# A change to a kernel

A Trainium2 kernel in Tile. Each change is traced through the code before it is run; then its result is given, and at the end why.

## The inputs

The reference program's inputs, by name, type and shape:

~~~text
x: float32 [1250, 768]
src: int32 [20000]
dst: int32 [20000]
L0_gnn_norm_g: float32 [768]
L0_gnn_norm_b: float32 [768]
L0_gnn_W1: float32 [768, 768]
L0_gnn_a_src1: float32 [4, 192]
L0_gnn_a_dst1: float32 [4, 192]
L0_gnn_b1: float32 [768]
L0_gnn_W2: float32 [768, 192]
L0_gnn_a_src2: float32 [2, 96]
L0_gnn_a_dst2: float32 [2, 96]
L0_gnn_b2: float32 [192]
L0_gnn_Wu: float32 [960, 768]
L0_gnn_bu: float32 [768]
L0_mix_w_qkv: float32 [768, 2304]
L0_mix_w_proj: float32 [768, 768]
L0_mix_b_proj: float32 [768]
L0_ffn_router_w: float32 [768, 8]
L0_ffn_w_gate: float32 [8, 768, 768]
L0_ffn_w_up: float32 [8, 768, 768]
L0_ffn_w_down: float32 [8, 768, 768]
L0_ffn_ws_gate: float32 [768, 384]
L0_ffn_ws_up: float32 [768, 384]
L0_ffn_ws_down: float32 [384, 768]
L0_ffn_sg_w: float32 [768, 1]
L0_ffn_sg_b: float32 [1]
~~~

## The kernel

This version passes the check below. Parts that the changes do not touch are left out, as marked.

~~~python
from contextlib import ExitStack
import concourse.bass as bass
import concourse.tile as tile
from concourse import mybir
from concourse.masks import make_identity
from concourse._compat import with_exitstack
F32 = mybir.dt.float32
F16 = mybir.dt.float16
BF16 = mybir.dt.bfloat16
I8 = mybir.dt.int8
I16 = mybir.dt.int16
I32 = mybir.dt.int32
# ... lines 13 to 15 left out
PSUM = bass.MemoryType.PSUM
P = 128
TP = 125
NT = 10
N = TP * NT
D = 768
KD = D // P
HALF = D // 2
CHUNKS = [(0, 375), (375, 375), (750, 500)]
EPS = 1e-5
SLOPE = 0.2
H1, C1 = 4, 192
H2, C2 = 2, 96
NH, HD = 12, 64
NPAIR = NH // 2
NE, HID, HS = 8, 768, 384
# ... lines 32 to 34 left out
PART = 64
NPART = P // PART
NBLK = -(-((NE - 2) * NPART - 2 * (-N // PART)) // NPART)
NSURE = -(-(2 * N + NE * PART // 2) // P)
NSLOT = NBLK * P
CO = H2 * (C2 + 1) + 2 * H2
CG = CO + 2
TINY = 2.0 ** -64
def part_bcast(ap, parts, n):
    return bass.AP(tensor=ap.tensor, offset=ap.offset, ap=[[0, parts], [1, n]])
@with_exitstack
def gps_block(ctx: ExitStack, tc: tile.TileContext, x, src, dst, norm_g, norm_b, W1, a_src1, a_dst1, b1,
              W2, a_src2, a_dst2, b2, Wu, bu, w_qkv, w_proj, b_proj, router_w, w_gate, w_up, w_down,
              ws_gate, ws_up, ws_down, sg_w, sg_b, out):
    nc = tc.nc
    const = ctx.enter_context(tc.tile_pool(name="const", bufs=1, reuse_waits="tile"))
    big = ctx.enter_context(tc.tile_pool(name="big", bufs=1, reuse_waits="tile"))
    dram = ctx.enter_context(tc.tile_pool(name="slots", bufs=1, space=bass.MemoryType.DRAM))
    xd = dram.tile([N, D], F32, name="xd")
    who = dram.tile([NSLOT, 2], I32, name="who")
    ys = dram.tile([2 * N, D], F32, name="ys")
    xd_t = xd.rearrange("(t p) d -> t p d", p=TP)
    who_b = who.rearrange("(b p) o -> b (p o)", p=P)
    who_p = who.rearrange("(b p) o -> p b o", p=P)
    ys_t = ys.rearrange("(r t p) d -> t p r d", r=2, p=TP)
    acc = big.tile([TP, NT, D], F32, name="acc")
    x_t = x.rearrange("(t p) d -> p t d", p=TP)
    ident = const.tile([P, P], F32, name="ident")
    make_identity(nc, ident)
    pair_mask = const.tile([P, P], F32, name="pair_mask")
    nc.vector.memset(pair_mask, 0.0)
    nc.vector.memset(pair_mask[0:HD, 0:HD], 1.0)
    nc.vector.memset(pair_mask[HD:P, HD:P], 1.0)
    sgb = const.tile([TP, 1], F32, name="sgb")
    b1w2 = const.tile([TP, CO], F32, name="b1w2")
    ctx_g = ExitStack()
    h1pool = ExitStack()
    h1p = h1pool.enter_context(tc.tile_pool(name="h1p", bufs=1, side="right", reuse_waits="tile"))
    G = h1p.tile([TP, NT, H1, CG], F32, name="G")
    s1 = h1p.tile([TP, NT, 2, H1], F32, name="s1")
    edpool = ExitStack()
    edp = edpool.enter_context(tc.tile_pool(name="edges", bufs=1, side="right", reuse_waits="tile"))
# ... lines 77 to 79 left out
                   allow_small_or_imprecise_dtypes=True)
    ident16 = edp.tile([TP, TP], F16, name="ident16")
    nc.gpsimd.tensor_copy(ident16, ident[:TP, :TP])
    lo = edp.tile([TP, ECH], F32, name="lo")
    lo16 = edp.tile([TP, ECH], F16, name="lo16")
    key = edp.tile([TP, ECH], F32, name="key")
# ... lines 86 to 92 stand in the diff
        r, q, y = (s[:, i, :] for i in range(3))
        nc.scalar.activation(r, ve, AF.Sqrt)
        nc.vector.reciprocal(y, r)
        nc.vector.tensor_mul(q, y, y)
        nc.vector.tensor_mul(q, q, ve)
        nc.vector.tensor_scalar(q, q, -0.5, 1.5, op0=ALU.mult, op1=ALU.add)
        nc.vector.tensor_mul(r, q, y)
        return r
    def moments(pool, srcs, name):
        n = len(srcs)
        mv = pool.tile([TP, n, 2], F32, name=f"{name}_mv", tag=f"mv{n}")
        for i, a in enumerate(srcs):
            st = pool.tile([TP, 2, 6], F32, name=f"{name}_st", tag="ln_st", bufs=4)
            for s in range(2):
                nc.vector.bn_stats(st[:, s, :], a[:, s * HALF:(s + 1) * HALF])
            nc.vector.bn_aggr(mv[:, i, :], st)
        ve = pool.tile([TP, n], F32, name=f"{name}_ve", tag=f"ve{n}")
        nc.vector.tensor_scalar(ve, mv[:, :, 1], EPS, None, op0=ALU.add)
        return mv, rsqrt(pool, ve, n, name)
    tokp = ExitStack()
    p1w_ = tokp.enter_context(tc.tile_pool(name="tokw", bufs=2, side="right", reuse_waits="tile"))
    def norm(t0):
        mv, r = moments(p1w_, [acc[:, t, :] for t in range(t0, t0 + 2)], f"ln1_{t0}")
        ve2 = p1w_.tile([TP, 2], F32, name="ve2")
        nc.vector.tensor_mul(ve2, r, r)
        nc.vector.tensor_mul(ve2, ve2, mv[:, :, 1])
        nc.vector.tensor_scalar(ve2, ve2, EPS, None, op0=ALU.add)
        return mv, r, rsqrt(p1w_, ve2, 2, f"ln2_{t0}")
    with tc.tile_pool(name="ph1", bufs=1, reuse_waits="tile") as p1, tc.tile_pool(name="ph1w", bufs=2, reuse_waits="tile") as p1w, \
            tc.tile_pool(name="ph1ps", bufs=2, space=PSUM, reuse_waits="tile") as ps:
        w2 = p1.tile([C2, 2 * H1, H2 * C2], F32, name="w2")
        nc.sync.dma_start(w2, W2.rearrange("(k p) f -> p k f", p=C2))
        w1_t = W1.rearrange("(k p) f -> p k f", p=P)
        wub = p1.tile([C2, H2, D], F32, name="wub0")
        w1s, w1d = [], []
        for k0 in range(0, KD, 2):
# ... lines 129 to 156 left out
        def turned(rows, n, w, name):
            pt = ps.tile([P, 4, P], F32, name=f"p_{name}", tag="tr")
# ... lines 159 to 178 left out
        for k in range(KD):
            wt = p1w.tile([C2, 2 * H1, P], F32, name="wt")
            for j0 in range(0, 2 * H1, 4):
                pt = ps.tile([P, 4, P], F32, name="p_w1", tag="tr")
# ... lines 183 to 207 left out
        pb2 = ps.tile([TP, 2, 512], F32, name="pb2", tag="mm", bufs=3)
        for s in range(2):
            half = slice(s * HALF, (s + 1) * HALF)
            nc.tensor.matmul(pb2[:, s, :HALF], ones[:2, :], br[:, half], start=True, stop=False)
            for h in range(H2):
                nc.tensor.matmul(pb2[:, s, :HALF], bc[:, 24 + h:25 + h].to_broadcast([C2, TP]), wub[:, h, half], start=False,
                                 stop=(h == H2 - 1))
        nc.scalar.copy(bias, pb2[:, :, :HALF])
        pb3 = ps.tile([TP, 2, 512], F32, name="pb3", tag="mm", bufs=3)
        for j in range(2 * H1):
            nc.tensor.matmul(pb3[:, 0, :CO], bc[:, j:j + 1].to_broadcast([C2, TP]), w2x[:, j, :CO], start=(j == 0), stop=(j == 2 * H1 - 1))
        nc.scalar.copy(b1w2, pb3[:, 0, :CO])
        for h in range(H2):
            o = h * (C2 + 1) + C2
            nc.gpsimd.memset(b1w2[:, o:o + 1], 1.0)
        ahead = norm(0)
# ... lines 224 to 227 left out
        for i, cols in enumerate((src_f, dst_f)):
            pe = ps.tile([P, 4, P], F32, name="pe", tag="tr")
            for j in range(2):
                nc.tensor.transpose(pe[:TP, j, :ECH // 2], ends_f[:, i, j * TP:(j + 1) * TP],
                                    ident[:ECH // 2, :ECH // 2])
            nc.vector.tensor_copy(cols.rearrange("p (r j) -> p j r", j=2), pe[:TP, 0:2, :ECH // 2])
        hi = p1.tile([TP, ECH], F32, name="hi")
        nc.vector.tensor_scalar(hi, src_f, float(TP), None, op0=ALU.is_ge)
        for m in range(2, HT):
            nc.vector.scalar_tensor_tensor(hi, src_f, float(m * TP), hi, op0=ALU.is_ge, op1=ALU.add)
        nc.vector.scalar_tensor_tensor(lo, hi, -float(TP), src_f, op0=ALU.mult, op1=ALU.add)
        nc.vector.tensor_copy(lo16, lo)
        nc.vector.scalar_tensor_tensor(key, dst_f, float(HT), hi, op0=ALU.mult, op1=ALU.add)
        base = p1.tile([TP, ECH], F32, name="base")
        nc.gpsimd.iota(base, pattern=[[TP * HT, ECH // 16], [8 * HT, 16]], base=-22 * HT, channel_multiplier=0,
                       allow_small_or_imprecise_dtypes=True)
# ... lines 244 to 253 stand in the diff
        nc.sync.dma_start(wkv0[:, :, j, :], kv_t[:, :, j + 1, 0:2 * P])
    with tc.tile_pool(name="cnt", bufs=1, reuse_waits="tile") as cp, \
            tc.tile_pool(name="tokps", bufs=2, space=PSUM, reuse_waits="tile") as ps, \
            tc.tile_pool(name="cntps", bufs=3, space=PSUM, reuse_waits="tile") as pcp:
        nobody = cp.tile([NBLK, P, 2], I32, name="nobody")
        nc.gpsimd.iota(nobody, pattern=[[0, P], [2 * N, 2]], base=0, channel_multiplier=0)
        nc.sync.dma_start(who_b, nobody.rearrange("b p o -> b (p o)"))
        off = cp.tile([TP, ECH], F32, name="off")
        nc.vector.tensor_scalar(off, rel, 0.0, None, op0=ALU.is_lt)
        nc.vector.scalar_tensor_tensor(off, rel, float(CW * HT), off, op0=ALU.is_ge, op1=ALU.add)
        offs = cp.tile([TP, 2], F32, name="offs")
        nc.vector.tensor_reduce(offs[:, 0:1], off, axis=AX.X, op=ALU.add)
        nc.vector.memset(offs[:, 1:2], 1.0)
        po = ps.tile([P, 4, P], F32, name="po", tag="tr")
        nc.tensor.matmul(po[0:1, 0, 0:1], offs[:, 0:1], offs[:, 1:2], start=True, stop=True)
        off_i = cp.tile([1, 1], I32, name="off_i")
        nc.vector.tensor_copy(off_i, po[0:1, 0, 0:1])
        NB = N // CB
        BC = CB * HT
        firsts = [c // 16 * TP + c % 16 * 8 - 22 for c in range(ECH)]
        reach = [range(max(f, 0) // CB, (min(f + CW, N) - 1) // CB + 1) for f in firsts]
        wide = [cp.tile([TP, 2 * BC], F16, name=f"wide{i}") for i in range(6)]
        for w in wide:
            nc.gpsimd.memset(w[:, BC:], 0.0)
        def counted(b, pc):
            nc.scalar.copy(cntT[:, :, b * CB:(b + 1) * CB], pc[:, :BC].rearrange("p (d h) -> p h d", h=HT))
# ... lines 280 to 282 left out
        def there(t):
            tok = slice(t * TP, (t + 1) * TP)
            nc.vector.tensor_tensor(cntT[:, t, tok], cntT[:, t, tok], ident[:TP, :TP], ALU.add)
            c16 = c16s[t % 2]
            nc.scalar.copy(c16, cntT[:, :, tok])
            for s0 in range(0, NT, 5):
                pt = ps.tile([P, 8, P], F16, name="ptc", tag="tr")
                for i in range(5):
                    nc.tensor.transpose(pt[:TP, i, :TP], c16[:, s0 + i, :], ident16)
                nc.vector.tensor_scalar(absent[:, t, s0 * TP:(s0 + 5) * TP].rearrange("p (s q) -> p s q", s=5),
                                        pt[:TP, 0:5, :TP], 0.0, -1.0, op0=ALU.is_equal, op1=ALU.mult)
        c16s = [cp.tile([TP, NT, TP], F16, name=f"c16_{i}") for i in range(2)]
# ... lines 295 to 307 left out
                        open_[b] = pcp.tile([TP, 512], F32, name="pc")
# ... lines 309 to 317 left out
        for t0 in range(0, NT, 2):
            ts = range(t0, t0 + 2)
            mv, r, r2 = ahead
            if t0 + 2 < NT:
                ahead = norm(t0 + 2)
            for i, t in enumerate(ts):
                tok = slice(t * TP, (t + 1) * TP)
# ... lines 325 to 327 left out
                for k0 in range(0, KD, 3):
                    pt = ps.tile([P, 4, P], F32, name="pt", tag="tr")
# ... lines 330 to 343 left out
        for _ in parts:
# ... lines 345 to 352 left out
                pcs = [pcp.tile([TP, 512], F32, name="pc") for _ in bs]
# ... lines 354 to 363 left out
    p3 = ctx_g.enter_context(tc.tile_pool(name="gat", bufs=1, reuse_waits="tile"))
    pmx = ctx_g.enter_context(tc.tile_pool(name="gatmax", bufs=2, reuse_waits="tile"))
    ps_m = ctx_g.enter_context(tc.tile_pool(name="gatps", bufs=2, space=PSUM, reuse_waits="tile"))
    W = N // 2
    NH2 = NT // 2
    SPLIT = [(0, W // 2), (W // 2, W - W // 2)]
    def rows(cols, n, name, scale=1.0):
        r = p3.tile([8, N], F32, name=name, tag="rows")
        for j, (c0, cw) in enumerate(CHUNKS):
            pt = ps_m.tile([P, 512], F32, name="m_row", tag="m")
# ... lines 374 to 388 left out
        def tile(self, h, dt):
            junk = pmx.tile([TP, N], BF16, name="junk", bufs=1)
            nc.vector.tensor_tensor_reduce(out=junk, in0=self.ssb, in1=absent[:, dt, :], scale=1.0,
                                           scalar=-3.0e38, op0=ALU.add, op1=ALU.max,
                                           accum_out=self.mx[:, dt, h:h + 1])
# ... lines 394 to 405 left out
    with tc.tile_pool(name="ph2", bufs=1, reuse_waits="tile") as p2:
# ... lines 407 to 416 left out
        with tc.tile_pool(name="kvw", bufs=2, side="right", reuse_waits="tile") as p2w, tc.tile_pool(name="kvps", bufs=2, space=PSUM, reuse_waits="tile") as ps:
# ... lines 418 to 421 left out
            for pr in range(0, NPAIR, 2):
# ... lines 423 to 429 left out
                for t in range(NT):
                    tok = slice(t * TP, (t + 1) * TP)
# ... lines 432 to 451 left out
        with tc.tile_pool(name="qw", bufs=2, reuse_waits="tile") as p2w, tc.tile_pool(name="qps", bufs=2, space=PSUM, reuse_waits="tile") as ps:
            for t0, qt in ((0, 4), (4, 4), (8, 2)):
                qw = qt * TP
                tok = slice(t0 * TP, t0 * TP + qw)
                at = early.tile([P, KD, 2, 2 * P], F32, name="at", tag="early").rearrange("p k j f -> p k (j f)")
# ... lines 457 to 470 left out
                for i in range(qt):
                    pu = ps.tile([TP, 2, 512], F32, name="pu2", bufs=1)
# ... lines 473 to 476 left out
                    av = acc[:, t0 + i, :].rearrange("p (s d) -> p s d", s=2)
                    nc.vector.tensor_add(av, pu[:, :, :HALF], av)
    def attend(pw, ss, ss02, rrow, H, begin, step, finish, fill=lambda half: None):
        for half in range(2):
            for h in range(H):
                r = pmx.tile([TP, 2, W], F32, name="r", tag="ssb")
                nc.gpsimd.dma_start(r, bass.AP(tensor=rrow.tensor, offset=rrow.offset + h * N + half * W,
                                             ap=[[0, TP], [H * N, 2], [1, W]]))
                sums = begin()
                for st in range(NT):
                    ea = pw.tile([TP, W], F32, name="ea", bufs=2)
                    nc.scalar.activation(ea, r[:, 0, :], AF.Exp, bias=ss[:, st, h:h + 1])
                    eb = pw.tile([TP, W], F32, name="eb", bufs=2)
                    nc.scalar.activation(eb, r[:, 1, :], AF.Exp, bias=ss02[:, st, h:h + 1])
                    nc.vector.tensor_max(ea, ea, eb)
                    u = pw.tile([TP, W], F32, name="u", bufs=3)
                    nc.vector.scalar_tensor_tensor(u, ea, 1.0, cntT[:, st, half * W:(half + 1) * W],
                                                   op0=ALU.min, op1=ALU.mult)
                    step(sums, st, h, u)
                    fill(half)
                finish(sums, half, h)
    wu0 = early.tile([P, KD, 2, 2 * P], F32, name="wu0", tag="early").rearrange("p k j f -> p k (j f)")[:, :, :HALF]
    wu_t = Wu[0:D, :].rearrange("(k p) f -> p k f", p=P)
    nc.sync.dma_start(wu0, wu_t[:, :, :HALF])
    with tc.tile_pool(name="h2p", bufs=1, reuse_waits="tile") as hp, tc.tile_pool(name="gatw", bufs=2, reuse_waits="tile") as pw:
        h2 = hp.tile([TP, NT, CO], F32, name="h2")
        with tc.tile_pool(name="g1ps", bufs=NH2, space=PSUM, reuse_waits="tile") as ps_a:
            def step1(pa, st, h, u):
                for i in range(NH2):
                    nc.tensor.matmul(pa[i][:, :CO + 1], u[:, i * TP:(i + 1) * TP], G[:, st, h, :CO + 1],
                                     start=(st == 0), stop=(st == NT - 1))
            def finish1(pa, half, h):
                for i in range(NH2):
                    t = half * NH2 + i
                    rd = pw.tile([TP, 1], F32, name="rd")
                    nc.vector.reciprocal(rd, pa[i][:, CO:CO + 1])
                    nc.vector.scalar_tensor_tensor(h2[:, t, :], pa[i][:, :CO], rd, b1w2 if h == 0 else h2[:, t, :],
                                                   op0=ALU.mult, op1=ALU.add)
# ... lines 515 to 521 stand in the diff
            wus = [wu0, wp2.tile([P, KD, HALF], F32, name="wu1")]
            nc.sync.dma_start(wus[1], wu_t[:, :, HALF:])
            wub = wp2.tile([C2 + 1, H2, D + 1], F32, name="wub")
            nc.sync.dma_start(wub[:C2, :, :D], Wu[D:D + H2 * C2, :].rearrange("(k p) f -> p k f", p=C2))
# ... lines 526 to 542 stand in the diff
                    next(parts, None)
            def step2(pa, st, h, u):
                for i, (c0, cw) in enumerate(SPLIT):
                    nc.tensor.matmul(pa[:C2 + 1, i, :cw], h2[:, st, h * (C2 + 1):(h + 1) * (C2 + 1)],
                                     u[:, c0:c0 + cw], start=(st == 0), stop=(st == NT - 1))
            def finish2(pa, half, h):
                numT = pw.tile([C2 + 1, W], F32, name="numT")
                for i, (c0, cw) in enumerate(SPLIT):
                    nc.scalar.copy(numT[:, c0:c0 + cw], pa[:C2 + 1, i, :cw])
                for i in range(NH2):
                    t = half * NH2 + i
                    rd = pw.tile([TP, 1], F32, name="rd")
                    for s, w in ((1, HALF + 1), (0, HALF)):
                        pm = ps_f.tile([P, 512], F32, name="pm")
                        nc.tensor.matmul(pm[:TP, :w], numT[:, i * TP:(i + 1) * TP],
                                         wub[:, h, s * HALF:s * HALF + w], start=True, stop=True)
                        if s == 1:
                            nc.vector.reciprocal(rd, pm[:TP, HALF:HALF + 1])
                        av = acc[:, t, s * HALF:(s + 1) * HALF]
                        nc.vector.scalar_tensor_tensor(av, pm[:TP, :HALF], rd, av, op0=ALU.mult, op1=ALU.add)
            o = H2 * (C2 + 1)
            second = Largest("g2", h2[:, :, o:o + H2], h2[:, :, o + H2:o + 2 * H2], H2)
            for h in range(H2):
                second.head(h)
                for t in range(NT):
                    second.tile(h, t)
# ... lines 569 to 606 stand in the diff
                                base=0, pattern=[[1, TP]], channel_multiplier=-1)
        steps = pw.tile([TP, NE, -(-N // PART)], F32, name="steps", bufs=1)
        nc.gpsimd.iota(steps, pattern=[[0, NE], [PART, -(-N // PART)]], base=0, channel_multiplier=0,
                       allow_small_or_imprecise_dtypes=True)
        jb = pw.tile([TP, NBLK * NPART, NE], F32, name="jb", bufs=1)
        nc.gpsimd.iota(jb, pattern=[[1, NBLK * NPART], [0, NE]], base=0, channel_multiplier=0,
                       allow_small_or_imprecise_dtypes=True)
        odd = pw.tile([TP, -(-NBLK // 2), 2], F32, name="odd", bufs=1)
        nc.gpsimd.iota(odd, pattern=[[0, -(-NBLK // 2)], [1, 2]], base=0, channel_multiplier=0,
                       allow_small_or_imprecise_dtypes=True)
        rev = pw.tile([TP, NT, NE], F32, name="rev", bufs=1)
        nc.gpsimd.iota(rev, pattern=[[0, NT], [-1, NE]], base=NE, channel_multiplier=0,
                       allow_small_or_imprecise_dtypes=True)
# ... lines 620 to 643 stand in the diff
        pb = pw.tile(S3, F32, name="r_p", bufs=1)
        nc.vector.tensor_sub(pb, lg[:, :, 0:NE], mx[:, :, None].to_broadcast(S3))
        nc.scalar.activation(pb, pb, AF.Exp)
        nc.vector.tensor_reduce(mx, pb, axis=AX.X, op=ALU.add)
        nc.vector.reciprocal(mx, mx)
        nc.vector.tensor_mul(pb, pb, mx[:, :, None].to_broadcast(S3))
        top, hot = [], []
        for r in range(2):
            m = pw.tile([TP, NT], F32, name=f"r_m{r}", bufs=1)
            nc.vector.tensor_reduce(m, pb, axis=AX.X, op=ALU.max)
            o = pw.tile(S3, F32, name=f"r_o{r}", bufs=1)
            nc.vector.tensor_tensor(o, pb, m[:, :, None].to_broadcast(S3), ALU.is_equal)
            nc.vector.tensor_mul(o, o, rev)
            f = pw.tile([TP, NT], F32, name=f"r_f{r}", bufs=1)
            nc.vector.tensor_reduce(f, o, axis=AX.X, op=ALU.max)
            nc.vector.tensor_tensor(o, rev, f[:, :, None].to_broadcast(S3), ALU.is_equal)
            if r == 0:
                nc.vector.scalar_tensor_tensor(pb, o, -2.0, pb, op0=ALU.mult, op1=ALU.add)
            top.append(m)
# ... lines 663 to 669 stand in the diff
        nc.vector.memset(seen[:, 0, :], 0.0)
        for t in range(NT):
            nc.vector.tensor_add(seen[:, t + 1, :], pc[:, 1, t, :], seen[:, t, :])
        cmp = pw.tile([TP, NE, -(-N // PART)], F32, name="cmp", bufs=1)
        nc.vector.tensor_tensor(cmp, seen[:, NT, :, None].to_broadcast([TP, NE, -(-N // PART)]), steps, ALU.is_gt)
        nb = pw.tile([TP, NE], F32, name="nb", bufs=1)
        nc.vector.tensor_reduce(nb, cmp, axis=AX.X, op=ALU.add)
        nc.vector.tensor_scalar(nb, nb, float(NPART), None, op0=ALU.max)
        sb = pw.tile([TP, NE + 1], F32, name="sb", bufs=1)
        nc.vector.memset(sb[:, 0:1], 0.0)
        for e in range(NE):
            nc.vector.tensor_add(sb[:, e + 1:e + 2], sb[:, e:e + 1], nb[:, e:e + 1])
        first = pw.tile(S3, F32, name="first", bufs=1)
        nc.vector.scalar_tensor_tensor(first, sb[:, None, 0:NE].to_broadcast(S3), float(PART), seen[:, 0:NT, :],
                                       op0=ALU.mult, op1=ALU.add)
        nc.vector.tensor_add(first, first, pc[:, 0])
        at = pw.tile([TP, 2, NT], F32, name="at", bufs=1)
        for r in range(2):
            pick = pw.tile(S3, F32, name="pick")
            nc.vector.tensor_mul(pick, hot[r], first)
            nc.vector.tensor_reduce(at[:, r, :], pick, axis=AX.X, op=ALU.add)
        nc.vector.tensor_copy(slot, at)
        puts = []
        for t in range(NT):
            for r in range(2):
                put = nc.gpsimd.indirect_dma_start(
                    out=who, out_offset=bass.IndirectOffsetOnAxis(ap=slot[:, r, t:t + 1], axis=0),
# ... lines 697 to 699 left out
                puts.append(put)
        get = nc.sync.dma_start(ids, who_p)
# ... lines 702 to 704 left out
        ends = pw.tile([TP, NBLK * NPART, NE], F32, name="ends", bufs=1)
        nc.vector.tensor_tensor(ends, jb, sb[:, None, 1:NE + 1].to_broadcast([TP, NBLK * NPART, NE]), ALU.is_ge)
        pe = pw.tile([TP, NBLK, NPART], F32, name="pe", bufs=1)
        nc.vector.tensor_reduce(pe, ends.rearrange("p (b i) e -> p b i e", i=NPART), axis=AX.X, op=ALU.add)
        nc.vector.tensor_scalar(pe, pe, float(NE - 1), None, op0=ALU.min)
        be = pw.tile([TP, NBLK + 1], F32, name="be", bufs=1)
        nc.vector.tensor_copy(be[:, 0:NBLK], pe[:, :, NPART - 1])
        nc.vector.tensor_copy(be[:, NBLK:NBLK + 1], sb[:, NE:NE + 1])
        nc.vector.tensor_copy(blk, be)
        nc.vector.tensor_tensor(pe, pe, be[:, 0:NBLK, None].to_broadcast([TP, NBLK, NPART]), ALU.is_equal)
        nc.vector.tensor_tensor(pe, pe, odd.rearrange("p b i -> p (b i)")[:, 0:NBLK, None].to_broadcast([TP, NBLK, NPART]),
                                ALU.is_equal)
        nc.vector.tensor_copy(place, pe)
        den = pw.tile([TP, NT], F32, name="r_den", bufs=1)
        nc.vector.tensor_add(den, top[0], top[1])
        nc.vector.reciprocal(den, den)
        nc.scalar.activation(al, lg[:, :, NE], AF.Sigmoid, bias=sgb)
        rest = pw.tile([TP, NT], F32, name="rest", bufs=1)
        nc.vector.tensor_scalar(rest, al, -1.0, 1.0, op0=ALU.mult, op1=ALU.add)
        nc.vector.tensor_mul(den, den, rest)
        for r in range(2):
            nc.vector.tensor_mul(g2[:, :, r], top[r], den)
        for c0, cw in CHUNKS:
            for f in range(nh):
                pg = sps.tile([P, 512], F32, name="pg")
# ... lines 730 to 742 stand in the diff
    with tc.tile_pool(name="fps", bufs=1, space=PSUM, reuse_waits="tile") as ps:
        n_part = nc.values_load(blk[0:1, NBLK:NBLK + 1], min_val=0, max_val=NBLK * NPART)
        two = range(2)
        rings.append(wb.tile([P, 2, KD, D], F32, name="wd"))
        xin = [xpool.tile([P, D], F32, name=f"xin{i}") for i in two]
        xTs = [fw.tile([P, KD, P], F32, name=f"xT{i}") for i in two]
        hs = [fw.tile([P, D], F32, name=f"h{i}") for i in two]
        hTs = [fw.tile([P, KD, P], F32, name=f"hT{i}") for i in two]
        yo = [fw.tile([P, D], F32, name=f"y{i}") for i in two]
        ptr = [ps.tile([P, 3, P], F32, name=f"ptr{i}") for i in two]
        pgs = [ps.tile([P, 512], F32, name=f"pgb{i}") for i in two]
        pus = [ps.tile([P, 512], F32, name=f"pub{i}") for i in two]
        pd = ps.tile([P, 2, 512], F32, name="pdb")
        experts, spots = {}, {}
        def gather(j):
            nc.gpsimd.indirect_dma_start(
                out=xin[j % 2], out_offset=None, in_=xd,
                in_offset=bass.IndirectOffsetOnAxis(ap=ids[:, j, 0:1], axis=0),
                bounds_check=N - 1, oob_is_err=False)
        def fetch(j, i):
            if i == 0:
                experts[j] = nc.sync.value_load(blk[0:1, j:j + 1], min_val=0, max_val=NE - 1)
            w = (w_gate, w_up, w_down)[i]
            nc.sync.dma_start(rings[i][:, j % 2], w[bass.ds(experts[j], 1)].rearrange("o (k p) f -> p (o k) f", p=P))
        def places(j):
            at = [j % 2] * NPART
            if j > 0:
                for i in range(NPART - 1):
                    at[i] = nc.tensor.value_load(place[0:1, j, i:i + 1], min_val=0, max_val=1)
            spots[j] = at
        def product(j, i, pt, rows, s):
            for k in range(KD):
                for q, at in enumerate(spots[j]):
                    part = slice(q * PART, (q + 1) * PART)
                    w = rings[i][:, at] if isinstance(at, int) else rings[i][:, bass.ds(at, 1)].rearrange(
                        "p o k f -> p (o k) f")
                    nc.tensor.matmul(pt[part, :HALF], rows[:, k, part], w[:, k, s * HALF:(s + 1) * HALF],
                                     start=(k == 0), stop=(k == KD - 1))
        def turned(dst, src):
            for i in two:
                for k in range(3):
                    nc.tensor.transpose(ptr[i][:, k, :], src[:, (3 * i + k) * P:(3 * i + k + 1) * P], ident)
                nc.scalar.copy(dst[:, 3 * i:3 * i + 3, :], ptr[i])
# ... lines 786 to 789 left out
        def gate(j, s):
            h = hs[j % 2][:, s * HALF:(s + 1) * HALF]
            product(j, 0, pgs[s], xTs[j % 2], s)
            nc.scalar.activation(h, pgs[s][:, :HALF], AF.Sigmoid)
            nc.vector.tensor_mul(h, h, pgs[s][:, :HALF])
        def up(j, s):
            h = hs[j % 2][:, s * HALF:(s + 1) * HALF]
            product(j, 1, pus[s], xTs[j % 2], s)
            nc.vector.tensor_mul(h, h, pus[s][:, :HALF])
        def down(j):
            y = yo[j % 2]
            for s in two:
                product(j, 2, pd[:, s], hTs[j % 2], s)
            nc.vector.tensor_copy(y.rearrange("p (s d) -> p s d", s=2), pd[:, :, :HALF])
            nc.gpsimd.indirect_dma_start(
                out=ys, out_offset=bass.IndirectOffsetOnAxis(ap=ids[:, j, 1:2], axis=0),
                in_=y, in_offset=None, bounds_check=2 * N - 1, oob_is_err=False)
        for j in two:
            gather(j)
            for i in range(2):
                fetch(j, i)
        fetch(0, 2)
        places(0)
        rows(0)
        for j in range(NSURE):
# ... lines 815 to 827 left out
            if j + 2 < NSURE:
                gather(j + 2)
            if more:
                rows(j + 1)
            if j > 0:
                down(j - 1)
                fetch(j, 2)
        hidden(NSURE - 1)
        down(NSURE - 1)
        with ExitStack() as deeper:
            for j in range(NSURE, NBLK):
                deeper.enter_context(tc.If(n_part > j * NPART))
                gather(j)
                for i in range(3):
                    fetch(j, i)
                places(j)
                rows(j)
                for s in two:
                    gate(j, s)
                for s in two:
                    up(j, s)
                hidden(j)
                down(j)
    blocks.close()
    out_t = out.rearrange("(t p) d -> p t d", p=TP)
    with tc.tile_pool(name="comb", bufs=1, reuse_waits="tile") as cb, tc.tile_pool(name="cps", bufs=3, space=PSUM, reuse_waits="tile") as ps:
        ygs = [cb.tile([TP, 2, D], F32, name=f"yg{t}") for t in range(NT)]
        for t in range(NT):
            nc.sync.dma_start(ygs[t], ys_t[t])
        def routed(t):
            for r in range(2):
                nc.vector.scalar_tensor_tensor(acc[:, t, :], ygs[t][:, r, :], g2[:, t, r:r + 1], acc[:, t, :],
                                               op0=ALU.mult, op1=ALU.add)
        def store(t):
            nc.sync.dma_start(out_t[:TP - 5, t, :], acc[:TP - 5, t, :])
            nc.scalar.dma_start(out_t[TP - 5:, t, :], acc[TP - 5:, t, :])
        LATE = 3
        for t in range(NT):
            pd = ps.tile([TP, 2, 512], F32, name="pds")
            for s in range(2):
                for f in range(nh):
                    nc.tensor.matmul(pd[:, s, :HALF], hTs_s[:, f, t * TP:(t + 1) * TP],
                                     wsd[:, f, s * HALF:(s + 1) * HALF], start=(f == 0), stop=(f == nh - 1))
            if t > 2 * LATE:
                routed(t)
            av = acc[:, t, :].rearrange("p (s d) -> p s d", s=2)
            nc.vector.scalar_tensor_tensor(av, pd[:, :, :HALF], al[:, t:t + 1], av, op0=ALU.mult, op1=ALU.add)
            if t > 2 * LATE:
                store(t)
            if t >= LATE:
                for u in range(2 * (t - LATE), 2 * (t - LATE) + 2):
                    if u <= 2 * LATE:
                        routed(u)
                        store(u)
_G, _M, _F = "L0_gnn_", "L0_mix_", "L0_ffn_"
_INS = ["x", "src", "dst"] + [_G + n for n in (
    "norm_g", "norm_b", "W1", "a_src1", "a_dst1", "b1", "W2", "a_src2", "a_dst2", "b2", "Wu", "bu")] + [
    _M + n for n in ("w_qkv", "w_proj", "b_proj")] + [_F + n for n in (
        "router_w", "w_gate", "w_up", "w_down", "ws_gate", "ws_up", "ws_down", "sg_w", "sg_b")]
def kernel(**inputs):
    import numpy as _np
    import concourse.bacc as _bacc
    import concourse.tile as _tile
    from concourse.bass_utils import run_bass_kernel_spmd as _run
    nc = _bacc.Bacc("TRN2", target_bir_lowering=False, num_devices=1)
    arrays, args = {}, []
    for name in _INS:
        a = _np.ascontiguousarray(inputs[name])
        arrays[f"in_{name}_dram"] = a
        args.append(nc.dram_tensor(f"in_{name}_dram", a.shape, mybir.dt.from_np(a.dtype), kind="ExternalInput").ap())
    args.append(nc.dram_tensor("out_0_dram", (N, D), F32, kind="ExternalOutput").ap())
# ... lines 899 to 902 left out
~~~

## The check

Each version is built for the chip and then run in the instruction-level simulator with its race detector on. The run must end, and the outputs must be finite and agree with the reference within bounds. A version can fail by a data race, a semaphore race, a deadlock, NaN or inf, wrong values, a read of memory that it has not written, or a refusal by the build. The simulator fills memory that was never written with NaN and refuses most reads of bytes that still belong to an earlier tile. Tile gives a tile its slot at its first write; tiles of one tag take their slots in the order in which the code first writes them, while other ready work may be reordered; a deadlock over slots is found when the kernel is built.

## Change 1, to the kernel above

~~~diff
--- before.py
+++ after.py
@@ -86,7 +86,8 @@
     rel = edp.tile([TP, ECH], F32, name="rel")
     bw = edp.tile([TP, 2, 2 * CG], F32, name="bw")
     bias = edp.tile([TP, 2, HALF], F32, name="bias")
-    xnp = ctx_g.enter_context(tc.tile_pool(name="xnp", bufs=1, reuse_waits="tile"))
+    turned_ = ExitStack()
+    xnp = turned_.enter_context(tc.tile_pool(name="xnp", bufs=1, reuse_waits="tile"))
     xnT = xnp.tile([P, KD, N], F32, name="xnT")
     def rsqrt(pool, ve, n, name):
         s = pool.tile([TP, 3, n], F32, name=f"{name}_rs", tag=f"rs{n}")
@@ -244,10 +245,10 @@
         nc.vector.tensor_sub(rel, key, base)
     def weights(dst_tile, w):
         nc.sync.dma_start(dst_tile, w.rearrange("(k p) f -> p k f", p=P))
+    early = turned_.enter_context(tc.tile_pool(name="early", bufs=1, reuse_waits="tile"))
     gp = ctx_g.enter_context(tc.tile_pool(name="graph", bufs=1, reuse_waits="tile"))
     cntT = gp.tile([TP, NT, N], I16, name="cntT")
     absent = gp.tile([TP, NT, N], I8, name="absent")
-    early = ctx_g.enter_context(tc.tile_pool(name="early", bufs=1, reuse_waits="tile"))
     kv_t = w_qkv.rearrange("(k p) (j f) -> p k j f", p=P, j=3)
     wkv0 = early.tile([P, KD, 2, 2 * P], F32, name="wkv0", tag="early")
     for j in range(2):
@@ -515,7 +516,66 @@
             attend(pw, s1[:, :, 0, :], ss02, rrow, H1,
                    lambda: [ps_a.tile([TP, 512], F32, name="pa") for _ in range(NH2)], step1, finish1)
         h1pool.close()
+        fp = ctx.enter_context(tc.tile_pool(name="ffn", bufs=1, side="right", reuse_waits="tile"))
+        g2 = fp.tile([TP, NT, 2], F32, name="g2")
+        al = fp.tile([TP, NT], F32, name="al")
+        slot = fp.tile([TP, 2, NT], I32, name="slot")
+        blk = fp.tile([TP, NBLK + 1], I32, name="blk")
+        place = fp.tile([TP, NBLK, NPART], I32, name="place")
+        ids = fp.tile([P, NBLK, 2], I32, name="ids")
+        lg = fp.tile([TP, NT, NE + 1], F32, name="lg")
+        rw = fp.tile([P, KD, NE + 1], F32, name="rw")
+        nc.scalar.dma_start(rw[:, :, 0:NE], router_w.rearrange("(k p) e -> p k e", p=P))
+        nc.scalar.dma_start(rw[:, :, NE:NE + 1], sg_w.rearrange("(k p) e -> p k e", p=P))
+        def normed(ts, pw, ps):
+            n = len(ts)
+            mv = pw.tile([TP, n, 2], F32, name=f"ln3_mv{ts[0]}", bufs=1)
+            for i, t in enumerate(ts):
+                st = pw.tile([TP, 2, 6], F32, name="ln3_st", bufs=2)
+                for s in range(2):
+                    nc.vector.bn_stats(st[:, s, :], acc[:, t, s * HALF:(s + 1) * HALF])
+                nc.vector.bn_aggr(mv[:, i, :], st)
+                yield
+            ve = pw.tile([TP, n], F32, name=f"ln3_ve{ts[0]}", bufs=1)
+            nc.vector.tensor_scalar(ve, mv[:, :, 1], EPS, None, op0=ALU.add)
+            r = rsqrt(pw, ve, n, f"ln3_{ts[0]}")
+            yield
+            for i, t in enumerate(ts):
+                xf = pw.tile([TP, D], F32, name="xf", bufs=2)
+                nc.vector.tensor_scalar(xf, acc[:, t, :], mv[:, i, 0:1], r[:, i:i + 1], op0=ALU.subtract, op1=ALU.mult)
+                nc.gpsimd.dma_start(xd_t[t], xf)
+                for k0 in range(0, KD, 3):
+                    pt = ps.tile([P, 512], F32, name="ptf", tag="m")
+                    pk = pt.rearrange("p (k q) -> p k q", q=P)
+                    for k in range(3):
+                        nc.tensor.transpose(pk[:, k, :TP], xf[:, (k0 + k) * P:(k0 + k + 1) * P], ident[:TP, :TP])
+                    nc.scalar.copy(xnT[:, k0:k0 + 3, t * TP:(t + 1) * TP], pk[:, 0:3, :TP])
+                yield
+        def routes(groups, pw, ps):
+            pl = ps.tile([P, 512], F32, name="pl", tag="m")
+            for k in range(KD):
+                for q, ts in enumerate(groups):
+                    cw = len(ts) * TP
+                    nc.tensor.matmul(pl[32 * q:32 * q + NE + 1, :cw], rw[:, k, :], xnT[:, k, ts[0] * TP:ts[0] * TP + cw],
+                                     start=(k == 0), stop=(k == KD - 1))
+            yield
+            lr = pw.tile([P, 3 * TP], F32, name="lr", bufs=1)
+            for q, ts in enumerate(groups):
+                nc.scalar.copy(lr[32 * q:32 * q + NE + 1, :len(ts) * TP], pl[32 * q:32 * q + NE + 1, :len(ts) * TP])
+            pt = ps.tile([P, 512], F32, name="plt", tag="m")
+            n = sum(len(ts) for ts in groups)
+            pk = pt[:, :n * (NE + 1)].rearrange("p (t e) -> p t e", e=NE + 1)
+            m = 0
+            for q, ts in enumerate(groups):
+                own = slice(32 * q, 32 * q + NE + 1)
+                for i in range(len(ts)):
+                    nc.tensor.transpose(pk[:TP, m, :], lr[own, i * TP:(i + 1) * TP], ident[own, own])
+                    m += 1
+            t0 = groups[0][0]
+            nc.vector.tensor_copy(lg[:, t0:t0 + n, :], pk[:TP])
+            yield
         with tc.tile_pool(name="wup", bufs=1, side="right", reuse_waits="tile") as wp2, \
+                tc.tile_pool(name="lnp", bufs=1, side="right", reuse_waits="tile") as lnp, \
                 tc.tile_pool(name="wups", bufs=2, space=PSUM, reuse_waits="tile") as ps_u, \
                 tc.tile_pool(name="g2ps", bufs=1, space=PSUM, reuse_waits="tile") as ps_a, \
                 tc.tile_pool(name="g2ps2", bufs=2, space=PSUM, reuse_waits="tile") as ps_f:
@@ -526,17 +586,17 @@
             nc.gpsimd.memset(wub[:, :, D:D + 1], 0.0)
             nc.gpsimd.memset(wub[C2:C2 + 1, :, :], 0.0)
             nc.gpsimd.memset(wub[C2:C2 + 1, :, D:D + 1], 1.0)
+            halves = [range(half * NH2, (half + 1) * NH2) for half in range(2)]
             def update():
-                for s in range(2):
-                    for t in range(NT):
-                        pu = ps_u.tile([TP, 512], F32, name="pu")
-                        for k in range(KD):
-                            nc.tensor.matmul(pu[:, :HALF], xnT[:, k, t * TP:(t + 1) * TP], wus[s][:, k, :],
-                                             start=(k == 0), stop=(k == KD - 1))
-                            if k % 2:
-                                yield
-                        av = acc[:, t, s * HALF:(s + 1) * HALF]
-                        nc.vector.tensor_add(av, pu[:, :HALF], av)
+                for t, s in [(t, s) for ts in halves for s in range(2) for t in ts]:
+                    pu = ps_u.tile([TP, 512], F32, name="pu")
+                    for k in range(KD):
+                        nc.tensor.matmul(pu[:, :HALF], xnT[:, k, t * TP:(t + 1) * TP], wus[s][:, k, :],
+                                         start=(k == 0), stop=(k == KD - 1))
+                        if k % 2:
+                            yield
+                    av = acc[:, t, s * HALF:(s + 1) * HALF]
+                    nc.vector.tensor_add(av, pu[:, :HALF], av)
             parts = update()
             def some(n):
                 for _ in range(n):
@@ -569,38 +629,39 @@
                     some(1)
             some(6)
             ss02, rrow = second.columns()
-            some(6)
+            some(10)
+            def ahead():
+                ts = halves[0]
+                yield from normed(ts, lnp, ps_m)
+                yield from routes((ts[:3], ts[3:]), lnp, ps_m)
+            others = ahead()
+            def fill(half):
+                if half == 1:
+                    next(others, None)
+                some(1)
             attend(pw, second.ss, ss02, rrow, H2, lambda: ps_a.tile([P, 2, 512], F32, name="pn2"), step2, finish2,
-                   lambda half: some(2 - half))
+                   fill)
+            for _ in others:
+                pass
             some(3 * 2 * NT)
+            wsg = [early.tile([P, KD, 2, 2 * P], F32, name="wsg", tag="early").rearrange("p k j f -> p (k j f)")[
+                :, :KD * HS].rearrange("p (k f) -> p k f", f=HS)]
+            nc.sync.dma_start(wsg[0], ws_gate.rearrange("(k p) f -> p k f", p=P))
     ctx_g.close()
-    fp = ctx.enter_context(tc.tile_pool(name="ffn", bufs=1, reuse_waits="tile"))
-    g2 = fp.tile([TP, NT, 2], F32, name="g2")
-    al = fp.tile([TP, NT], F32, name="al")
-    slot = fp.tile([TP, 2, NT], I32, name="slot")
-    blk = fp.tile([TP, NBLK + 1], I32, name="blk")
-    place = fp.tile([TP, NBLK, NPART], I32, name="place")
-    ids = fp.tile([P, NBLK, 2], I32, name="ids")
     nh = HS // P
-    hTs_s = fp.tile([P, nh, N], F32, name="hTs_s")
-    wsd = fp.tile([P, nh, D], F32, name="wsd")
-    xpool = ctx.enter_context(tc.tile_pool(name="xpool", bufs=1, reuse_waits="tile"))
-    wa = ctx.enter_context(tc.tile_pool(name="wa", bufs=1, reuse_waits="tile"))
+    xpool = ctx.enter_context(tc.tile_pool(name="xpool", bufs=1, side="right", reuse_waits="tile"))
+    hTs_s = xpool.tile([P, nh, N], F32, name="hTs_s")
+    wsd = xpool.tile([P, nh, D], F32, name="wsd")
+    wa = ctx.enter_context(tc.tile_pool(name="wa", bufs=1, side="right", reuse_waits="tile"))
     rings = [wa.tile([P, 2, KD, D], F32, name=f"w{n}") for n in "gu"]
     sh = ExitStack()
     shp = sh.enter_context(tc.tile_pool(name="shared", bufs=1, reuse_waits="tile"))
-    wsgu = shp.tile([P, KD, 2, HS], F32, name="wsgu")
-    nc.sync.dma_start(wsgu[:, :, 0, :], ws_gate.rearrange("(k p) f -> p k f", p=P))
-    nc.sync.dma_start(wsgu[:, :, 1, :], ws_up.rearrange("(k p) f -> p k f", p=P))
+    wsg.append(shp.tile([P, KD, HS], F32, name="wsu"))
+    nc.sync.dma_start(wsg[1], ws_up.rearrange("(k p) f -> p k f", p=P))
     nc.sync.dma_start(wsd, ws_down.rearrange("(k p) f -> p k f", p=P))
-    xfT = shp.tile([P, KD, N], F32, name="xfT")
     sact = sh.enter_context(tc.tile_pool(name="sact", bufs=2, reuse_waits="tile"))
     sps = sh.enter_context(tc.tile_pool(name="sps", bufs=2, space=PSUM, reuse_waits="tile"))
-    with tc.tile_pool(name="fln", bufs=2, reuse_waits="tile") as pw, tc.tile_pool(name="flnps", bufs=1, space=PSUM, reuse_waits="tile") as ps:
-        rw = pw.tile([P, KD, NE + 1], F32, name="rw", bufs=1)
-        nc.scalar.dma_start(rw[:, :, 0:NE], router_w.rearrange("(k p) e -> p k e", p=P))
-        nc.scalar.dma_start(rw[:, :, NE:NE + 1], sg_w.rearrange("(k p) e -> p k e", p=P))
-        lg = pw.tile([TP, NT, NE + 1], F32, name="lg", bufs=1)
+    with tc.tile_pool(name="fln", bufs=2, reuse_waits="tile") as pw, tc.tile_pool(name="flnps", bufs=2, space=PSUM, reuse_waits="tile") as ps:
         tri = pw.tile([TP, 2, TP], F32, name="tri", bufs=1)
         nc.gpsimd.memset(tri, 1.0)
         nc.gpsimd.affine_select(out=tri[:, 0, :], in_=tri[:, 0, :], compare_op=ALU.is_gt, fill=0.0,
@@ -620,24 +681,11 @@
         number = pw.tile([TP, 2, NT, 2], I32, name="number", bufs=1)
         for r in range(2):
             nc.gpsimd.iota(number[:, r], pattern=[[TP, NT], [r * N, 2]], base=0, channel_multiplier=1)
-        norms = []
-        for t0, n in ((0, 2), (2, 4), (6, 4)):
-            mv, r = moments(pw, [acc[:, t, :] for t in range(t0, t0 + n)], f"ln3_{t0}")
-            norms += [(mv[:, i, 0:1], r[:, i:i + 1]) for i in range(n)]
-        for t in range(NT):
-            tok = slice(t * TP, (t + 1) * TP)
-            xf = pw.tile([TP, D], F32, name="xf", bufs=3)
-            nc.vector.tensor_scalar(xf, acc[:, t, :], *norms[t], op0=ALU.subtract, op1=ALU.mult)
-            nc.gpsimd.dma_start(xd_t[t], xf)
-            for k0 in range(0, KD, 3):
-                pt = ps.tile([P, 3, TP], F32, name="ptf", bufs=2)
-                for k in range(3):
-                    nc.tensor.transpose(pt[:, k, :], xf[:, (k0 + k) * P:(k0 + k + 1) * P], ident[:TP, :TP])
-                nc.scalar.copy(xfT[:, k0:k0 + 3, tok], pt)
-            pl = ps.tile([TP, NE + 1], F32, name="pl")
-            for k in range(KD):
-                nc.tensor.matmul(pl, xfT[:, k, tok], rw[:, k, :], start=(k == 0), stop=(k == KD - 1))
-            nc.vector.tensor_copy(lg[:, t, :], pl)
+        for ts in (range(NH2, NH2 + 3), range(NH2 + 3, NT)):
+            for _ in normed(ts, pw, ps):
+                pass
+        for _ in routes((range(NH2, NH2 + 2), range(NH2 + 2, NT)), pw, ps):
+            pass
         S3 = [TP, NT, NE]
         mx = pw.tile([TP, NT], F32, name="r_mx", bufs=1)
         nc.vector.tensor_reduce(mx, lg[:, :, 0:NE], axis=AX.X, op=ALU.max)
@@ -663,7 +711,7 @@
             hot.append(o)
         both = pw.tile(S3, F32, name="both", bufs=1)
         nc.vector.tensor_add(both, hot[0], hot[1])
-        pc = ps.tile([TP, 2, NT, NE], F32, name="pc")
+        pc = ps.tile([P, 512], F32, name="pc", tag="m")[:TP, :2 * NT * NE].rearrange("p (i t e) -> p i t e", i=2, e=NE)
         for i in range(2):
             nc.tensor.matmul(pc[:, i], tri[:, i, :], both, start=True, stop=True)
         seen = pw.tile([TP, NT + 1, NE], F32, name="seen", bufs=1)
@@ -730,13 +778,14 @@
                 pu = sps.tile([P, 512], F32, name="pu3")
                 for pt, i in ((pg, 0), (pu, 1)):
                     for k in range(KD):
-                        nc.tensor.matmul(pt[:, :cw], wsgu[:, k, i, f * P:(f + 1) * P], xfT[:, k, c0:c0 + cw],
+                        nc.tensor.matmul(pt[:, :cw], wsg[i][:, k, f * P:(f + 1) * P], xnT[:, k, c0:c0 + cw],
                                          start=(k == 0), stop=(k == KD - 1))
                 sg = sact.tile([P, 512], F32, name="sgs")
                 nc.scalar.activation(sg[:, :cw], pg[:, :cw], AF.Sigmoid)
                 nc.vector.tensor_mul(sg[:, :cw], sg[:, :cw], pg[:, :cw])
                 nc.vector.tensor_mul(hTs_s[:, f, c0:c0 + cw], sg[:, :cw], pu[:, :cw])
     sh.close()
+    turned_.close()
     blocks = ExitStack()
     wb = blocks.enter_context(tc.tile_pool(name="wb", bufs=1, reuse_waits="tile"))
     fw = blocks.enter_context(tc.tile_pool(name="fw", bufs=1, reuse_waits="tile"))
~~~

### Trace

1. The hunks, in order.
   - Hunk 1: `xnp` moves from `ctx_g` to a new stack `turned_`.
   - Hunk 2: pool `early` also moves to `turned_` and opens before `graph`.
   - Hunk 3: a right-side pool `ffn` holds `g2`, `al`, `slot`, `blk`, `place`, `ids`, `lg` and `rw`. Generators `normed` and `routes` are added, with PSUM tag "m", as is the right-side pool `lnp`.
   - Hunk 4: `update()` now walks tokens by halves.
   - Hunk 5: `some(10)`, `ahead`, a new `fill`, and a tile `wsg` of tag "early". After `ctx_g.close()`, `xpool` and `wa` go right and `wsu` replaces half of `wsgu`.
   - Hunk 6: tokens 5 to 9 go through `normed` and `routes`.
   - Hunk 7: `pc` becomes a view of a tag "m" bank.
   - Hunk 8: the shared expert reads `wsg[i]` and `xnT`, and `turned_.close()` follows `sh.close()`.

2. Do the pools close in stack order? On the left the visible order is const, big, xnp, early, graph, gat, gatmax, then h2p and gatw. `ctx_g.close()` removes gatmax, gat and graph and leaves xnp and early. shared, sact and fln are opened above them, and `sh.close()` then `turned_.close()` unwinds these correctly. On the right, `h1pool.close()` precedes ffn; wup and lnp close before xpool and wa open. The order holds.

3. Does the space still fit in the second attention? The right side held G at 10*4*200*4 = 32000 bytes plus s1 at 320 during the first attention. It now holds ffn at about 1440, wup at 9216+6152, and lnp at about 7.9 KB (two `xf` of 3072 and `lr` of 1500). That is about 25 KB, less than the 32.3 KB that already fit beside the same left pools.

4. Does the space fit in the router phase? With tiles rounded to 32 bytes:
   - Constants and acc: 32576. xnT: 30016. early: 12288. wsu: 9216. sact: 4096. Together 88192.
   - Right side: ffn 1440, xpool 15008+9216+6144 = 30368, wa 73728. Together 105536.
   - fln: about 17984 from its printed tiles (`xf` 6144, `ends` 1664, `jb` 1664, `lr` 1504 and the small ones).

   The sum is about 211712, against about 208 KiB. It fits on the printed lines by a little over 1 KB; tiles in left-out lines could alter that, so no refusal is claimed from it.

5. PSUM banks. Second attention: gatps 2, wups 2, g2ps 2 (`pn2` spans two banks), g2ps2 2, which makes 8. Router phase: sps 4 (`pg`, `pu3`, two each) and flnps 2 under one tag, so 6. `pc` uses 2*10*8*4 = 640 bytes of one bank. These fit.

6. Can `normed` overwrite `xnT` before `update` has read it? A tile of `update` yields three times, so the first ten tiles need 31 resumptions, the last of which issues the final add. Before half 1 come 20 from the head loop's `some(1)`, then 6, 10 and 20 from half 0, which is 56. All matmuls reading tokens 0 to 624 are issued, and Tile orders the later writes behind them. The last tile of half 1 needs resumption 61, reached during half 1's 20 calls. Those reads touch tokens 625 to 1249, which `normed` rewrites only in fln.

7. Is `acc` final for tokens 0 to 4 when `normed` reads it? `attend` runs half 0 with h=0 and h=1, each with `finish2`, before any call with `half == 1`. Both finishes and both update adds are issued by then. `ahead` has 5+1+5+2 = 13 yields, within 20 calls, and the drain loop covers a remainder. This closes.

8. Accumulation in `pl`: groups q=0 (375 columns) and q=1 (250 columns) interleave over k in one bank, at partitions 0:9 and 32:41. Each `start` clears only its own quadrant, as the Trainium skill's PSUM page gives it, and 1500 bytes stay in the bank. No partial sum is lost.

9. The transposes in `routes`: `lr[own, ...]` with q=0 starts at partition 0 and with q=1 at partition 32, so they use row tiles 0 and 32. Both write `pk[:TP, m, :]`, partitions 0:125 of one bank. In the first call m=0,1,2 come from row tile 0 and m=3,4 from row tile 32. Is m=2 ordered with m=3 beyond the queue? Tile gives two TensorE instructions queue order only, and no other instruction stands between. The Trainium skill's PSUM page says that row tiles writing one bank × quadrant together raise PSUM_COLLISION, at four or more fp32 columns; here there are nine. This is a real exposure for a run that gets this far.

10. The `wsg` view. The tile is `[P, KD, 2, 2 * P]` = [128, 6, 2, 256]. `.rearrange("p k j f -> p k (j f)")` yields three dimensions, [128, 6, 512]. `[:, :KD * HS]` then asks for 0:2304 of the second dimension, whose size is 6. Whether the slice is clipped or refused, the result is not two-dimensional. Next comes `.rearrange("p (k f) -> p k f", f=HS)`, whose left side names two dimensions. Could it be legal in some reading? With the slice clipped, the operand is still [128, 6, 512]: two pattern axes against three, and 6 does not divide by f=384. The neighbour `wu0` uses the same first rearrange but indexes `[:, :, :HALF]`, consistent with three dimensions. A flat [128, 3072], which 2304 would suit, is never formed.

11. When is that line executed? It is plain Python in the body of `gps_block`, after `some(3 * 2 * NT)`, with no condition. It runs on every build, before scheduling and before any simulation.

12. Remaining places: `rw` and `lg` are written before their reads in both halves. `wsd` is loaded before its use. `fw`, `wb` and the right side total about 200 KB after `turned_.close()`. Nothing there comes earlier.

13. Weighing: step 10 is certain on every build and precedes the bank collision of step 9, which needs a run. The forecast is that tracing the kernel stops at the `wsg` rearrange, so the build refuses it.

Verdict before the run: the build refuses it (chance of passing: 4 in 100).

### Result

The version failed with a data race.

~~~text
PsumBankConflict: PSUM bank conflict (core 0): PE WRITE(plt_13242) and the earlier PE WRITE(plt_13242) both use PSUM bank 1, partitions 0-31, and nothing orders them: the earlier instruction is PE instruction #2328 and engine PE is only synchronized with PE instructions through #2323. PSUM collision: two Tensor Engine matmuls from different row tiles (stationary operands at SBUF partitions 0 and 32, tiling mode 32x128) write the same PSUM bank quadrant (partitions 0-124 and 0-124) without ordering. The PE array runs different row tiles of one tiling mode concurrently; on trn2 this is NRT error 1004 (PSUM_COLLISION) at 4 or more fp32 columns per matmul and silently wrong sums at 1-2 columns.
Prior Instruction I-13245 :  PE Matmult out=[dt.float32@plt_13242_set+18:[[512, 125], [1, 9]]] in=[dt.float32@ident_67_set:[[128, 9], [1, 9]], dt.float32@lr_13239_set+250:[[375, 9], [1, 125]]] start_tensor_calc=True stop_tensor_calc=True is_transpose=True tile_size=(32, 128) tile_position=(0, 0) 
Current Instruction I-13246 :  PE Matmult wait:S[Activation_49]>=490 out=[dt.float32@plt_13242_set+27:[[512, 125], [1, 9]]] in=[dt.float32@ident_67_set+4128:[[128, 9], [1, 9]], dt.float32@lr_13239_set+12000:[[375, 9], [1, 125]]] start_tensor_calc=True stop_tensor_calc=True is_transpose=True tile_size=(32, 128) tile_position=(32, 0) 
~~~

## Trying a fix

Step 9 found it. Instructions I-13245 and I-13246 write `plt_13242` at offsets 18 and 27, m=2 and m=3, from `tile_position` (0, 0) and (32, 0), unordered. The first call of `routes` sets it off; the second shares it. Each row tile needs its own bank.

~~~diff
--- before.py
+++ after.py
@@ -563,15 +563,12 @@
             for q, ts in enumerate(groups):
                 nc.scalar.copy(lr[32 * q:32 * q + NE + 1, :len(ts) * TP], pl[32 * q:32 * q + NE + 1, :len(ts) * TP])
-            pt = ps.tile([P, 512], F32, name="plt", tag="m")
-            n = sum(len(ts) for ts in groups)
-            pk = pt[:, :n * (NE + 1)].rearrange("p (t e) -> p t e", e=NE + 1)
-            m = 0
             for q, ts in enumerate(groups):
+                n = len(ts)
+                pt = ps.tile([P, 512], F32, name="plt", tag="m")
+                pk = pt[:, :n * (NE + 1)].rearrange("p (t e) -> p t e", e=NE + 1)
                 own = slice(32 * q, 32 * q + NE + 1)
-                for i in range(len(ts)):
-                    nc.tensor.transpose(pk[:TP, m, :], lr[own, i * TP:(i + 1) * TP], ident[own, own])
-                    m += 1
-            t0 = groups[0][0]
-            nc.vector.tensor_copy(lg[:, t0:t0 + n, :], pk[:TP])
+                for i in range(n):
+                    nc.tensor.transpose(pk[:TP, i, :], lr[own, i * TP:(i + 1) * TP], ident[own, own])
+                nc.vector.tensor_copy(lg[:, ts[0]:ts[0] + n, :], pk[:TP])
             yield
         with tc.tile_pool(name="wup", bufs=1, side="right", reuse_waits="tile") as wp2, \
@@ -646,5 +643,5 @@
             some(3 * 2 * NT)
             wsg = [early.tile([P, KD, 2, 2 * P], F32, name="wsg", tag="early").rearrange("p k j f -> p (k j f)")[
-                :, :KD * HS].rearrange("p (k f) -> p k f", f=HS)]
+                :, :, :HS]]
             nc.sync.dma_start(wsg[0], ws_gate.rearrange("(k p) f -> p k f", p=P))
     ctx_g.close()
~~~

Each row tile now fills its own tag "m" tile. Of the two slots, the second `plt` likely reuses that of `pl`, whose readers, the copies into `lr`, precede the transposes, so no slot deadlock follows and no bank is added. The run contradicts step 10's refusal, yet the `wsg` view remains doubtful; it now takes the indexing of `wu0`, with HS equal to HALF. The remaining risk is a later fault that the stop hid. Chance of passing: 83 in 100.

The patched version was refused by the build.

~~~text
IndexError: too many indices for AP: access pattern is 2-dimensional, but 3 were indexed
  line 946, in kernel: gps_block(tc, *args)
  line 644, in gps_block: wsg = [early.tile([P, KD, 2, 2 * P], F32, name="wsg", tag="early").rearrange("p k j f -> p (k j f)")[
~~~

### A second try, on top of the first

The run shows that the first try's second edit was wrong; its first edit, which splits `plt` by row tile, was not reached by a simulation. The message quotes line 644 with `rearrange("p k j f -> p (k j f)")`, so the view of `wsg` is flat, [128, 3072]. The second edit indexed it as `[:, :, :HS]`, three indices on a 2-dimensional pattern, hence the IndexError. Step 10's objection therefore does not hold for the line as built. The original `[:, :KD * HS]` takes 6*384 = 2304 of 3072 columns, and `rearrange("p (k f) -> p k f", f=HS)` makes [128, 6, 384] of them, the shape that the load of `ws_gate` and the products with `xnT` need. The repair restores that line only. The bank collision keeps its own cure, one tile for each row tile.

~~~diff
--- before.py
+++ after.py
@@ -643,5 +643,5 @@
             some(3 * 2 * NT)
             wsg = [early.tile([P, KD, 2, 2 * P], F32, name="wsg", tag="early").rearrange("p k j f -> p (k j f)")[
-                :, :, :HS]]
+                :, :KD * HS].rearrange("p (k f) -> p k f", f=HS)]
             nc.sync.dma_start(wsg[0], ws_gate.rearrange("(k p) f -> p k f", p=P))
     ctx_g.close()
~~~

The restored line has already built in the version that failed with the race, so tracing should pass it. In `routes` the transposes from partitions 0 and 32 then write separate tiles, each evacuated by its own copy into `lg`, which closes the collision in both calls. Two slots of tag "m" suffice, since `pl` is read before the transposes. What remains is a fault after the first race, which no run has yet reached. Chance of passing: 85 in 100.

The patched version passed the check.

The pass confirms that a bank for each row tile closes the collision in `routes`; the patched version was not run on a chip. With `wsg` restored, the `plt` split is the only difference from the failing version, so the run tests it alone. It cures the fault and gives up one shared bank and copy. "Each row tile needs its own bank" is too strong: a single row tile, or a wait that orders the writes of the two, would also do.

## Why change 1 failed

The rule comes from the message and from the Trainium skill's PSUM page: different row tiles of one tiling mode need ordering when they write one bank and quadrant, and TensorE's queue does not give it. A chip could meet the fault too, if the two writes overlap in time: nine fp32 columns exceed the four at which error 1004 was measured. The old router never met this, because its matmuls into `pl` contracted over all 128 partitions and no transpose started at partition 32.

The trace in hindsight. Step 9 found the pair, m=2 against m=3, and the rule. Steps 10 and 13 went wrong by ranking a refusal of the `wsg` line above it as certain. Step 11 is right that the line runs on every build, and the first run executed PE instructions, so the build had accepted it. Step 10 took the first rearrange for that of `wu0`, with three dimensions, although the diff already reads `"p k j f -> p (k j f)"`. The second run's message calls the pattern 2-dimensional: the flat [128, 3072] is formed after all. The first try kept that doubt against the result already shown, and its edit of the line caused the refusal.

Step 13 is right that the collision shows only in a run. The one wait that the message prints on m=3 is on an Activation semaphore, which does not order it after m=2. The later call, with two and three tokens, has the same shape at m=1 and m=2; the failing run's message does not report that pair. The counts of 56 and 61 resumptions and the 640 bytes of `pc` recount correctly. Step 12's total does not: `fw`, `wb` and the right side come to 24576 + 36864 + 105536 = 166976 bytes, and about 200 KB is reached only with the 32576 bytes of constants and `acc`. Nothing turns on it, since both fit.

To carry over. When a change stacks small groups at different start partitions, such as 0 and 32, and then transposes or multiplies them with few contraction rows, check whether TensorE writes from different row tiles of one tiling mode share a PSUM bank and quadrant with no wait or explicit drain that orders them, since queue order does not separate them.
